# A change to a kernel

A Trainium2 kernel in raw Bass. Each change is traced through the code before it is run; then its result is given, and at the end why.

## The inputs

The reference program's inputs, by name, type and shape:

~~~text
x: float32 [1250, 512]
src: int32 [40000]
dst: int32 [40000]
edge_weight1: float32 [40000, 1]
L0_gnn_eps: float32 [4]
L0_gnn_We: float32 [4, 1, 512]
L0_gnn_be: float32 [4, 512]
L0_gnn_W1: float32 [4, 512, 512]
L0_gnn_b1: float32 [4, 512]
L0_gnn_gamma: float32 [4, 512]
L0_gnn_beta: float32 [4, 512]
L0_gnn_W2: float32 [4, 512, 512]
L0_gnn_b2: float32 [4, 512]
~~~

## The kernel

This version passes the check below. Parts that the changes do not touch are left out, as marked.

~~~python
import numpy as np
import concourse.bass as bass
from concourse import mybir
from contextlib import ExitStack
def gnn_layers(nc, x_pad, src_t, src_late, dst_t, w_t, We, be, W1, W2, b2, vectors, eps, out):
    fp32 = mybir.dt.float32
    bf16 = mybir.dt.bfloat16
    fp32r = mybir.dt.float32r
    i32 = mybir.dt.int32
    ALU = mybir.AluOpType
    ACT = mybir.ActivationFunctionType
    P = 128
    L, D, _ = W1.shape
    C = D // P
    N = out.shape[0]
    BLOCKS = x_pad.shape[0] // P
    T_PAD = src_t.shape[1]
    EDGES = 32 * N
    WIN, RUN, MARGIN = 64, 8, 16
    PAIR = 2 * RUN
    STEP = 2 * PAIR
    T = -(-EDGES // P)
    LAST = T - (BLOCKS - 1) * STEP
    assert T_PAD == BLOCKS * STEP and STEP * P == P * EDGES // N
    QUADS = STEP // 4
    EPS = 1e-05
    TAIL = N - (BLOCKS - 1) * P + MARGIN
    WARM = 4
    GAP = 4
    GUARD = 2 * P
    PLACED = WIN + 2 * MARGIN
    table = nc.dram_tensor("node_table", (N, D), fp32, kind="Internal").ap()
    def quads_of(tiles, pair, sizes, split=RUN):
        ends = np.cumsum(sizes)
        return [[(pair * PAIR + 4 * q + k, pair * PAIR + j, int(j >= split))
                 for k, j in enumerate(tiles[end - size:end])]
                for q, (size, end) in enumerate(zip(sizes, ends))]
    alternating = [k // 2 + RUN * (k % 2) for k in range(PAIR)]
    FULL = quads_of(alternating, 0, [4] * 4) + quads_of(alternating, 1, [4] * 4)
    PARTS = 2
    SHARE = [4, 8, 8, 0, 7, 7, 6, 0]
    FINAL_SHARE = [4, 8, 8, 0, 10, 10, 0, 0]
    assert sum(SHARE[:4]) == sum(SHARE[4:]) == sum(FINAL_SHARE[:4]) == sum(FINAL_SHARE[4:]) == PARTS * BLOCKS
    SHORT = LAST - PAIR
    SPLIT = (SHORT + 1) // 2
    short = [k // 2 + SPLIT * (k % 2) for k in range(SHORT)]
    FINAL = quads_of(alternating, 0, [4] * 4) + quads_of(short, 1, [SHORT - 6, 3, 2, 1], SPLIT)
# ... lines 48 to 51 left out
    STEPS = [FULL] * (BLOCKS - 1) + [FINAL]
    ON_PE = [(quads[3][-1][1], quads[7][-1][1]) for quads in STEPS]
    PE_TILES = 2 * BLOCKS
    LANDINGS = [[16 * sum(tile not in ON_PE[i] for _, tile, _ in quad) for quad in quads]
                for i, quads in enumerate(STEPS)]
    def tiles_of(quads, h):
        tiles = [t for q in quads[4 * h:4 * h + 4] for t in q]
        windows = [[t for t in tiles if t[2] == win] for win in (0, 1)]
        return tiles, [w[0] for w in windows], [w[-1] for w in windows]
    ctx = ExitStack()
    with ctx:
        def sb(name, shape, dt=fp32):
            return ctx.enter_context(nc.sbuf_tensor(name, shape, dt))
        def sem(name):
            return ctx.enter_context(nc.semaphore(name))
        rows = sb("rows", [P, STEP, D])
        onehot = sb("onehot", [P, 2, PAIR, WIN])
        x_now = sb("x_now", [P, BLOCKS, D])
        table_parts = sb("table_parts", [P, PARTS, BLOCKS, D], fp32r)
        src_bc = sb("src_bc", [P, PE_TILES, P], mybir.dt.float16)
        src_cols = sb("src_cols", [P, PE_TILES])
        src_onehot = sb("src_onehot", [P, BLOCKS, P], fp32r)
        hT = sb("hT", [P, C, GUARD - MARGIN + BLOCKS * P])
        W1_sb = sb("W1_sb", [P, C, D])
        W2_sb = rows[:, W2_SLOT:W2_SLOT + C, :]
        b2_bc = sb("b2_bc", [P, D])
        be_bc = sb("be_bc", [P, D])
        We_bc = sb("We_bc", [P, D])
# ... lines 80 to 83 left out
        src_all = sb("src_all", [P, T_PAD], i32)
        def early(c, k, n=T_PAD):
            return hT[:, c, GUARD + k:GUARD + k + n]
        dst_all = early(3, 0).bitcast(i32)
        w_all = early(3, T_PAD)
        rest = early(3, 2 * T_PAD)
        starts = early(2, C * P)
        w_parts = sb("w_parts", [P, T_PAD + STEP, 3], bf16)
        w_parts_cur = sb("w_parts_cur", [P, STEP, 3], bf16)
        onehot_bf = sb("onehot_bf", [P, 2, PAIR, WIN], bf16)
        negw_all = sb("negw_all", [P, T_PAD])
        row_all = sb("row_all", [P, T_PAD])
        local_all = sb("local_all", [P, T_PAD])
        cols = sb("cols", [P, 2 * P])
        part = sb("part", [P, 1])
# ... lines 99 to 101 left out
        place = sb("place", [P, 2 * P])
# ... lines 103 to 107 left out
        ok = sb("ok", [P, 1])
        flag = sb("flag", [1, 1], i32)
        pair_w = sb("pair_w", [P, 3, 3])
        last_pair_w = sb("last_pair_w", [P, 2, 3])
        w_sum = sb("w_sum", [P, BLOCKS])
# ... lines 113 to 129 left out
        src_one = sb("src_one", [P, 1], i32)
        negw_one = sb("negw_one", [P, 1])
        row_one = sb("row_one", [P, 1])
        onehot_block = sb("onehot_block", [P, P])
        def pb(name, shape):
            return ctx.enter_context(nc.psum_tensor(name, shape, fp32))
        We_ps = pb("We_ps", [P, D])
        pair_ps = [pb(f"pair_ps{h}", [P, D]) for h in range(2)]
        uT_ps = pb("uT_ps", [P, C, P])
        h_ps = pb("h_ps", [P, C, P])
        y_ps = [pb(f"y_ps{b}", [P, D]) for b in range(3)]
        cols_ps = y_ps[2][:, P:P + WIN]
        node_ps = y_ps[2][:, 2 * P:2 * P + BLOCKS]
        x_loaded = [sem(f"x_loaded{k}") for k in range(BLOCKS // 2)]
        dst_loaded = sem("dst_loaded")
        w_loaded = sem("w_loaded")
        src_loaded = sem("src_loaded")
# ... lines 147 to 153 left out
        w_onehot_ready = [sem(f"w_onehot_ready{h}") for h in range(2)]
# ... lines 155 to 157 left out
        w_copied = sem("w_copied")
# ... lines 159 to 162 left out
        w_sum_ready = sem("w_sum_ready")
# ... lines 164 to 168 left out
        src_onehot_ready = sem("src_onehot_ready")
# ... lines 170 to 183 left out
        onehot_ready = sem("onehot_ready")
# ... lines 185 to 193 left out
        h_copied = sem("h_copied")
# ... lines 195 to 223 left out
        def y_stage(b):
            return rows[:, b, :]
        def table_stage(b):
            return rows[:, STEP // 2 + b, :]
        def last_h(c):
            return h_ps[:, 0, :] if c == 0 else y_ps[c - 1][:, 0:P]
        SLOW_SUMS = 8
        def real_rows(b):
            lo = MARGIN if b == 0 else 0
            hi = TAIL if b == BLOCKS - 1 else P
            cuts = [lo, hi] if hi % 16 == 0 else [lo, hi - hi % 16, hi]
            return [(a, z, b * P - MARGIN + a) for a, z in zip(cuts, cuts[1:])]
        WRITES = 16 * sum(len(real_rows(b)) for b in range(BLOCKS))
        PARAMS = 16 * 5
        def landed_count(q, l, i):
            of_step = [landings[q] for landings in LANDINGS]
            return sum(of_step) * l + sum(of_step[:i + 1])
        def diag(k, n=1):
            return early(k // (2 * C), k % (2 * C) * P, n * P)
        ORDER = [BLOCKS - 1] + list(range(BLOCKS - 1))
        MORE_WRITES = WRITES + 16 * len(real_rows(ORDER[-1]))
        HALVES = [slice(0, D // 2), slice(D // 2, D)]
        def y_half(h):
            return y_ps[(BLOCKS - 1 + h) % 3][:, HALVES[h]]
        FEW = 2
        GROUPS = [slice(0, FEW), slice(FEW, C)]
        LAG = 4
        AHEAD = 3
        HR_ORDER = [(m, c) for g in GROUPS for m in range(AHEAD) for c in range(C)[g]]
        HR_ORDER += [(m, c) for m in range(AHEAD, BLOCKS) for c in range(C)]
        EARLY = 4
        def hi_part(k):
            b = ORDER[k]
            nc.scalar.copy(table_parts[:, 0, b, :], table_stage(b)).then_inc(hi_ready, 1)
        def lo_part(engine, ops, k, n, ready):
            b = ORDER[k]
            engine.wait_ge(hi_ready, n + k + 1)
            ops.tensor_tensor(table_parts[:, 1, b, :], table_stage(b), table_parts[:, 0, b, :],
                              ALU.subtract).then_inc(ready, 1)
        def wait_alone(engine, semaphore, value):
            engine.wait_ge(semaphore, value)
            engine.sem_inc(waited, 1)
# ... lines 266 to 276 left out
            def write_block(b, part=slice(0, D)):
                for a, z, n in real_rows(b):
                    sp.dma_start(table[n:n + z - a, part], rows[a:z, STEP // 2 + b, part]).then_inc(table_written, 16)
# ... lines 280 to 330 left out
            def gather(l, i):
                for q, quad in enumerate(STEPS[i]):
                    if i == 0 and q == BLOCKS // 4:
                        wait_alone(pool, lo_ready, BLOCKS * (l + 1))
                    wait_alone(pool, quad_summed[q], BLOCKS * l + i + 1)
                    for slot, tile, _ in quad:
                        if tile in ON_PE[i]:
                            continue
                        t = STEP * i + tile
                        nc.gpsimd.indirect_dma_start(
                            rows[:, slot, :], None, table[:, :],
                            bass.IndirectOffsetOnAxis(src_all[:, t:t + 1], 0)).then_inc(landed[q], 16)
# ... lines 343 to 362 left out
        def _(act):
            def move_parts(step, h):
                nc.scalar.copy(w_parts_cur[:, h * PAIR:(h + 1) * PAIR, :],
                               w_parts[:, STEP * step + h * PAIR:STEP * step + (h + 1) * PAIR, :]).then_inc(w_cols_ready[h], 1)
# ... lines 367 to 369 left out
            def keep_consts():
                nc.scalar.copy(cols_ps, cols[:, 0:WIN])
                nc.scalar.copy(node_ps, node[:, :]).then_inc(consts_ready, 1)
            act.wait_ge(iotas, 1)
            keep_consts()
            act.wait_ge(We_loaded, 16)
            nc.scalar.copy(We_ps[:, :], We_bc[:, :]).then_inc(We_ready, 1)
            act.wait_ge(w_parts_ready, 1)
            move_parts(0, 0)
            move_parts(0, 1)
            def copy_w(n, to):
                act.wait_ge(w_summed[0], n + 2)
                act.wait_ge(w_summed[1], n + 2)
                for h in range(2):
                    nc.scalar.mul(to[:, h, :], y_ps[1][:, 3 * h:3 * h + 3], -1.0).then_inc(w_copied, 1)
            copy_w(0, pair_w)
            move_parts(BLOCKS - 1, 0)
            move_parts(BLOCKS - 1, 1)
            act.wait_ge(w_placed, 1)
            nc.scalar.activation(w_sum[:, 0:1], y_ps[1][:, 8:9], ACT.Copy, scale=ok[:, 0:1]).then_inc(w_sum_ready, 1)
            copy_w(1, last_pair_w)
            for k in range(0, PE_TILES, C):
                act.wait_ge(src_spread, k // C + 1)
                nc.scalar.copy(src_bc[:, k:k + C, :].rearrange("q b p -> q (b p)"),
                               y_ps[0][:, :]).then_inc(src_bc_ready, 1)
            for loaded in x_loaded:
                act.wait_ge(loaded, 16)
            act.wait_ge(w_sum_ready, 1)
            def next_w(i):
                act.wait_ge(w_copied, 2 * i + 4)
                nc.scalar.copy(pair_w[:, 2, :], pair_w[:, 1, :]).then_inc(w_shifted, 1)
                act.wait_ge(w_shifted, i + 1)
                if i == BLOCKS - 2:
                    for h in range(2):
                        nc.scalar.copy(pair_w[:, h, :], last_pair_w[:, h, :]).then_inc(w_copied, 1)
                else:
                    copy_w(i + 2, pair_w)
            def keep_w(i):
                act.wait_ge(w_placed, i + 2)
                nc.scalar.copy(w_sum[:, i + 1:i + 2], y_ps[1][:, 8:9]).then_inc(w_sum_ready, 1)
                wait_alone(act, w_sum_ready, i + 2)
            def scale_u(n, i):
                act.wait_ge(block_summed, n + 1)
                nc.scalar.copy(w_sum_cur[:, :], w_sum[:, bass.ds(i, 1)])
                nc.scalar.activation(u[:, :], x_now[:, bass.ds(i, 1), :].rearrange("p o d -> p (o d)"),
                                     ACT.Identity, scale=eps1[:, 0:1]).then_inc(u_scaled, 1)
            def copy_pair(h, n, summed, value):
                act.wait_ge(block_summed, n + 1)
                act.wait_ge(summed, value)
                nc.scalar.copy(pair_sb[:, h, :], pair_ps[h][:, :]).then_inc(pair_copied[h], 1)
            def finish_block(n, i):
                act.wait_ge(block_summed, n + 2)
                act.wait_ge(h_summed, n + 1)
                nc.scalar.copy(uT[:, :, :], uT_ps[:, :, :]).then_inc(uT_copied, 1)
            def finish_h(n, i):
                act.wait_ge(h_summed, n + 2)
                for c in range(C):
                    last = nc.scalar.activation(
                        hT[:, c:c + 1, bass.ds(P * i + GUARD - MARGIN, P)].rearrange("p o n -> p (o n)"),
                        h_ps[:, c, :], ACT.Identity, bias=vec[:, 0, c:c + 1])
                last.then_inc(h_copied, 1)
# ... lines 431 to 474 left out
                def std_of(g):
                    f = GROUPS[g]
                    act.wait_ge(var_ready, C * l + f.stop)
                    nc.scalar.activation(std[:, f], mv[:, f, 1], ACT.Sqrt, bias=eps_col[:, 0:1]).then_inc(std_ready, 1)
                def bn_relu(b, c):
                    at = GUARD - MARGIN + P * b
                    nc.scalar.activation(hT[:, c, at:at + P], hT[:, c, at:at + P], ACT.Relu,
                                         bias=bn_bias[:, c:c + 1], scale=bn_scale[:, c:c + 1]).then_inc(hr_ready, 1)
                def bn_relus(m):
                    for k, (place, c) in enumerate(HR_ORDER):
                        if place == m or m == 0 and place < AHEAD:
                            if k == 0:
                                std_of(0)
                                act.wait_ge(bn_ready, 2 * l + 1)
                            if k == FEW * (AHEAD - 1):
                                std_of(1)
                            if k == FEW * AHEAD:
                                act.wait_ge(bn_ready, 2 * l + 2)
                            bn_relu(ORDER[place], c)
                def prepare_layer():
                    act.wait_ge(We_loaded, 16 * (l + 2))
                    nc.scalar.copy(We_ps[:, :], We_bc[:, :]).then_inc(We_ready, 1)
                relu_places = [0] + list(range(AHEAD, BLOCKS))
                with act.If(l == L - 1):
                    def ln_std_of(k):
                        b = ORDER[k]
                        act.wait_ge(ln_var_ready, k + 1)
                        nc.scalar.activation(ln_std[:, b:b + 1], ln_mv[:, b, 1:2], ACT.Sqrt,
                                             bias=eps_col[:, 0:1]).then_inc(ln_std_ready, 1)
# ... lines 504 to 510 left out
                    def keep_block(k):
                        b = ORDER[k]
                        act.wait_ge(y_added, BLOCKS * l + k + 1)
                        nc.scalar.activation(x_now[:, b, :], y_stage(b), ACT.Relu,
                                             scale=mask[:, b:b + 1]).then_inc(x_updated, 1)
                        act.wait_ge(staged, BLOCKS * (l + 1) + k + 1)
                        hi_part(k)
# ... lines 518 to 530 left out
        def _(dve):
            done = [0]
            def then_wait(ins):
                done[0] += 1
                ins.then_inc(prep, 1)
                dve.wait_ge(prep, done[0])
# ... lines 537 to 544 left out
            dve.wait_ge(dst_loaded, 16)
            then_wait(nc.vector.tensor_scalar(row_all[:, :], dst_all[:, :], float(MARGIN), None, ALU.add))
            dve.wait_ge(iotas, 2)
            then_wait(nc.vector.tensor_tensor(local_all[:, :], row_all[:, :], starts[:, :], ALU.subtract))
            then_wait(nc.vector.tensor_scalar(rest[:, :], local_all[:, :], 0.0, None, ALU.is_lt))
            nc.vector.scalar_tensor_tensor(rest[:, :], local_all[:, :], float(WIN - 1), rest[:, :],
                                           ALU.is_gt, ALU.add, accum_out=bad[:, :]).then_inc(bad_counted, 1)
            dve.wait_ge(bad_summed, 1)
            then_wait(nc.vector.tensor_scalar(ok[:, :], y_ps[2][:, BLOCKS:BLOCKS + 1], 0.0, None, ALU.is_equal))
            nc.vector.tensor_scalar(flag[:, :], ok[0:1, 0:1], 0.0, None, ALU.is_equal).then_inc(flag_ready, 1)
            def make_onehot(i, h, to, ready, tiles=PAIR):
                at = STEP * i + h * PAIR
                nc.vector.tensor_tensor(
                    to[:, h, 0:tiles, :], cols_ps.unsqueeze(1).to_broadcast([P, tiles, WIN]),
                    local_all[:, at:at + tiles].unsqueeze(2).to_broadcast([P, tiles, WIN]),
                    ALU.is_equal).then_inc(ready, 1)
            def make_src_onehot(k):
                nc.vector.tensor_tensor(
                    src_onehot[:, :, :], node_ps.unsqueeze(2).to_broadcast([P, BLOCKS, P]),
                    src_bc[:, k:k + 1, :].to_broadcast([P, BLOCKS, P]),
                    ALU.is_equal).then_inc(src_onehot_ready, 1)
            dve.wait_ge(be_loaded, 16)
            for b in ORDER:
                dve.wait_ge(x_loaded[b // 2], 16)
                nc.vector.tensor_tensor(table_stage(b), x_now[:, b, :], be_bc[:, :], ALU.add).then_inc(staged, 1)
            dve.wait_ge(w_loaded, 16)
            then_wait(nc.vector.tensor_scalar(negw_all[:, :], w_all[:, :], -1.0, None, ALU.mult))
            dve.sem_inc(negw_ready, 1)
            left = negw_all
            for k in range(3):
                then_wait(nc.vector.tensor_copy(w_parts[:, 0:T_PAD, k], left[:, :]))
                if k < 2:
                    then_wait(nc.vector.tensor_tensor(rest[:, :], left[:, :], w_parts[:, 0:T_PAD, k], ALU.subtract))
                    left = rest
            dve.sem_inc(w_parts_ready, 1)
# ... lines 580 to 605 left out
            def w_onehots(n, i):
                for h in range(2):
                    dve.wait_ge(w_summed[h], n + 1)
                    make_onehot(i, h, onehot_bf, w_onehot_ready[h])
            w_onehots(0, 0)
            w_onehots(1, BLOCKS - 1)
            def messages(q, l, i):
                dve.wait_ge(landed[q], landed_count(q, l, i))
                for slot, tile, _ in STEPS[i][q]:
                    t = STEP * i + tile
                    We_of, row = We_ps[:, :], rows[:, slot, :]
                    if tile in ON_PE[i]:
                        dve.wait_ge(tile_gathered, PE_TILES * l + 2 * i + q // 4 + 1)
                        We_of, row = We_bc[:, :], y_ps[0][:, :]
                    last = nc.vector.scalar_tensor_tensor(rows[:, slot, :], We_of, negw_all[:, t:t + 1], row,
                                                          ALU.mult, ALU.max)
                last.then_inc(v_ready[q], 1)
            def finish_u(n, ready):
                dve.wait_ge(u_scaled, n + 1)
                return nc.vector.scalar_tensor_tensor(u[:, :], We_ps[:, :], w_sum_cur[:, 0:1], u[:, :],
                                                      ALU.mult, ALU.add).then_inc(ready, 1)
            def block_stats(n, i):
                dve.wait_ge(h_copied, n + 1)
                for c in range(C):
                    last = nc.vector.bn_stats(stats[:, c, bass.ds(i, 1), :].rearrange("p o s -> p (o s)"),
                                              hT[:, c:c + 1, bass.ds(P * i, P)].rearrange("p o n -> p (o n)"))
                return last
            def late_stats(slot, a, z):
                for c in range(C):
                    last = nc.vector.bn_stats(stats[:, c, slot, :], hT[:, c, a:z])
                return last
            def mean_and_variance(l, c):
                wait_alone(dve, stats_done, C * l + c + 1)
                nc.vector.bn_aggr(mv[:, c, :], stats[:, c, 2:BLOCKS + 2, :].rearrange("p s k -> p (s k)"),
                                  ).then_inc(var_ready, 1)
            def bn_scales(l, g):
                f = GROUPS[g]
                dve.wait_ge(std_ready, 2 * l + g + 1)
                nc.vector.reciprocal(rstd[:, f], std[:, f]).then_inc(bn_chain, 1)
                dve.wait_ge(bn_chain, 3 * (2 * l + g) + 1)
                dve.wait_ge(params_loaded, PARAMS * (l + 1))
                nc.vector.tensor_tensor(bn_scale[:, f], rstd[:, f], vec[:, 1, f], ALU.mult).then_inc(bn_chain, 1)
                dve.wait_ge(bn_chain, 3 * (2 * l + g) + 2)
                nc.vector.tensor_tensor(bn_shift[:, f], mv[:, f, 0], bn_scale[:, f], ALU.mult).then_inc(bn_chain, 1)
                dve.wait_ge(bn_chain, 3 * (2 * l + g) + 3)
                nc.vector.tensor_tensor(bn_bias[:, f], vec[:, 2, f], bn_shift[:, f], ALU.subtract).then_inc(bn_ready, 1)
            def kept_stats(i):
                for c in range(C):
                    last = nc.vector.bn_stats(stats[:, c, i, :], hT[:, c, P * i:P * (i + 1)])
                return last
            def edge_step(l, i):
                n = BLOCKS * l + i
                for h in range(2):
                    dve.wait_ge(quad_summed[4 * h + 3], n + 1)
                    make_onehot(i, h, onehot, onehot_ready, SHORT if i == BLOCKS - 1 and h == 1 else PAIR)
                    for q in range(4 * h, 4 * h + 4):
                        messages(q, l, i)
                        k = 2 * i + h + 1
                        if q in (3, 7) and k < PE_TILES:
                            make_src_onehot(k)
                        if q == 4 and i > 2:
                            dve.wait_ge(h_copied, n)
                            kept_stats(i - 1)
                        if q == 5 and i < BLOCKS - 2:
                            with dve.If(l == 0):
                                w_onehots(i + 2, i + 1)
                        if q == (6 if i < BLOCKS - 1 else 4):
                            finish_u(n, u_ready)
                        if q == 6 and i == BLOCKS - 1:
                            dve.wait_ge(h_copied, n + 1)
                            kept_stats(i)
                            late_stats(BLOCKS, GUARD + (BLOCKS - 2) * P, GUARD - MARGIN + (BLOCKS - 1) * P)
            dve.wait_ge(src_bc_ready, PE_TILES // C)
            dve.wait_ge(flag_ready, 1)
            slow = dve.value_load(flag[0:1, 0:1], min_val=0, max_val=1)
            with dve.Fori(0, L) as l:
# ... lines 682 to 685 left out
                wait_alone(dve, consts_ready, l + 1)
                with dve.If(slow == 0):
                    make_src_onehot(0)
                    for i in range(BLOCKS):
                        edge_step(l, i)
                    for c in range(C):
                        if c < C - 1:
# ... lines 693 to 695 left out
                        nc.vector.tensor_scalar(
                            hT[:, c, GUARD - MARGIN + (BLOCKS - 1) * P:GUARD - MARGIN + BLOCKS * P], last_h(c),
                            vec[:, 0, c:c + 1], None, ALU.add).then_inc(h_part_copied if c < C - 1 else h_copied, 1)
                        if c < C - 1:
                            dve.wait_ge(h_part_copied, (C - 1) * l + c + 1)
                        else:
                            dve.wait_ge(h_copied, BLOCKS * l + BLOCKS + 1)
                        if c == FEW:
                            bn_scales(l, 0)
# ... lines 705 to 708 left out
                with dve.Else():
# ... lines 710 to 715 left out
                    with dve.Fori(0, T) as t:
# ... lines 717 to 723 left out
                        for b in range(BLOCKS):
                            m = BLOCKS * (T * l + t) + b
                            dve.wait_ge(slow_chain, k0 + 2 + b)
                            nc.vector.tensor_scalar(onehot_block[:, :], cols[:, 0:P], float(P * b), row_one[:, 0:1],
                                                    ALU.add, ALU.is_equal).then_inc(slow_onehot, 1)
                            dve.wait_ge(slow_summed, m + 1)
                            nc.vector.tensor_tensor(sums[:, b, :], sums[:, b, :], y_ps[0][:, :],
# ... lines 731 to 749 left out
                def add_b2(k, b):
                    dve.wait_ge(y_summed, BLOCKS * l + k + 1)
                    nc.vector.tensor_tensor(y_stage(b), y_ps[k % 3][:, :], b2_bc[:, :], ALU.add).then_inc(y_added, 1)
                    dve.wait_ge(y_added, BLOCKS * l + k + 1)
                def add_b2_half(b, h):
                    summed, added = (half_summed, half_added) if h == 0 else (y_summed, y_added)
                    count = l + 1 if h == 0 else BLOCKS * (l + 1)
                    dve.wait_ge(summed, count)
                    nc.vector.tensor_tensor(y_stage(b)[:, HALVES[h]], y_half(h), b2_bc[:, HALVES[h]],
                                            ALU.add).then_inc(added, 1)
                    dve.wait_ge(added, count)
                with dve.If(l == L - 1):
                    def ln_second(k, b):
                        dve.wait_ge(ln_std_ready, k + 1)
                        nc.vector.reciprocal(ln_rstd[:, b:b + 1], ln_std[:, b:b + 1]).then_inc(ln_scaled, 1)
                        dve.wait_ge(ln_scaled, k + 1)
                        nc.vector.tensor_scalar(y_stage(b), table_stage(b), ln_mv[:, b, 0:1], ln_rstd[:, b:b + 1],
                                                ALU.subtract, ALU.mult).then_inc(ln_ready, 1)
# ... lines 768 to 801 left out
        def _(pe):
            pe.wait_ge(bad_counted, 1)
            nc.tensor.matmul(y_ps[2][:, BLOCKS:BLOCKS + 1], ones[:, :], bad[:, :],
                             start=True, stop=True).then_inc(bad_summed, 1)
            def sum_w(quads, n, kept=None):
                if kept is not None:
                    pe.wait_ge(w_sum_ready, kept)
                    pe.wait_ge(w_copied, 2 * n)
                for h in range(2):
                    pe.wait_ge(w_onehot_ready[h], n + 1)
                    pe.wait_ge(w_cols_ready[h], n + 1)
                    tiles, firsts, lasts = tiles_of(quads, h)
                    for t in tiles:
                        _, tile, win = t
                        last = nc.tensor.matmul(y_ps[1][WIN * win:WIN * (win + 1), 3 * h:3 * h + 3],
                                                onehot_bf[:, h, tile - h * PAIR, :], w_parts_cur[:, tile, :],
                                                start=t in firsts, stop=t in lasts)
                    last.then_inc(w_summed[h], 1)
            placements = [(k, m, at) for k in range(3) for m, at in enumerate((WIN, 0, P))]
            def place_w(n, some):
                pe.wait_ge(w_copied, 2 * n + 2)
                for k, m, at in some:
                    last = nc.tensor.matmul(y_ps[1][:, 8:9], place[:, at:at + P], pair_w[:, m, k:k + 1],
                                            start=(k, m) == (0, 0), stop=(k, m) == (2, 2))
                if some[-1] == placements[-1]:
                    last.then_inc(w_placed, 1)
            def spread_src(k):
                if k:
                    pe.wait_ge(src_bc_ready, k)
                nc.tensor.matmul(y_ps[0][:, :], ones[:, :], diag(C * k, C),
                                 start=True, stop=True).then_inc(src_spread, 1)
            sum_w(FULL, 0)
            pe.wait_ge(masks_ready, 1)
# ... lines 835 to 840 left out
            def sum_quad(q, l, i):
                h, quad = q // 4, STEPS[i][q]
                _, firsts, lasts = tiles_of(STEPS[i], h)
                pe.wait_ge(v_ready[q], BLOCKS * l + i + 1)
                for t in quad:
                    slot, tile, win = t
                    last = nc.tensor.matmul(pair_ps[h][WIN * win:WIN * (win + 1), :],
                                            onehot[:, h, tile - h * PAIR, :], rows[:, slot, :],
                                            start=t in firsts, stop=t in lasts)
                last.then_inc(quad_summed[q], 1)
            def edge_step(l, i):
                n = BLOCKS * l + i
                final = i == BLOCKS - 1
                for q in range(QUADS):
                    if q % 4 == 0:
                        pe.wait_ge(pair_copied[q // 4], n + 1)
                        pe.wait_ge(onehot_ready, 2 * n + q // 4 + 1)
                    sum_quad(q, l, i)
                    if 0 < i:
                        if q == 0:
                            open_block(n - 1, l, i - 1, True)
                            add_first_pair(n - 1)
                        if q == 1:
                            with pe.If(l == 0):
                                place_w(i + 1, placements)
                        if q == (1 if final else 2):
                            close_block(n - 1)
                        if q == 3:
                            product_h(n - 1, l)
                    gather_share(q, l, i, FINAL_SHARE if final else SHARE)
                    if q == 5 and final:
                        open_block(n, l, i, True)
                        add_first_pair(n)
                    if q == 6 and i < BLOCKS - 2:
                        with pe.If(l == 0):
                            sum_w(FULL, i + 2, i + 1)
            def gather_share(q, l, i, share):
                products = [(part, b) for part in range(PARTS) for b in range(BLOCKS)]
                start = sum(share[q // 4 * 4:q])
                if start == 0:
                    pe.wait_ge(src_onehot_ready, PE_TILES * l + 2 * i + q // 4 + 1)
                    if i == 0:
                        pe.wait_ge(early_lo_ready, EARLY)
                        pe.wait_ge(lo_ready, BLOCKS * (l + 1))
                for m in range(start, start + share[q]):
                    part, b = products[m]
                    last = nc.tensor.matmul(y_ps[0][:, :], src_onehot[:, b, :], table_parts[:, part, b, :],
                                            start=(m == 0), stop=(m == len(products) - 1))
                if share[q] and start + share[q] == len(products):
                    last.then_inc(tile_gathered, 1)
            def open_block(n, l, i, pairs):
                pe.wait_ge(u_ready, n + 1)
                pe.wait_ge(uT_copied, n + 1)
                chunks = [slice(c * P, (c + 1) * P) for c in range(C)]
                for c, f in enumerate(chunks):
                    last = nc.tensor.matmul(uT_ps[:, c, :], u[:, f], ident[:, :], start=(c == 0),
                                            stop=not pairs, skip_group_check=True)
                if not pairs:
                    last.then_inc(block_summed, 1)
                    return
                pe.wait_ge(carry_cleared, l + 1)
                pe.wait_ge(carry_copied, (BLOCKS - 1) * l + i + 1)
                for c, f in enumerate(chunks):
                    nc.tensor.matmul(uT_ps[:, c, 0:PLACED - WIN], carry[:, f], place[:, P:WIN + PLACED],
                                     start=False, stop=False, skip_group_check=True)
            def add_first_pair(n):
                pe.wait_ge(pair_copied[0], n + 2)
                for c in range(C):
                    f = slice(c * P, (c + 1) * P)
                    nc.tensor.matmul(uT_ps[:, c, 0:PLACED], pair_sb[:, 0, f], place[:, WIN:WIN + PLACED],
                                     start=False, stop=False, skip_group_check=True)
            def close_block(n):
                pe.wait_ge(pair_copied[1], n + 2)
                for c in range(C):
                    last = nc.tensor.matmul(uT_ps[:, c, WIN:P], pair_sb[:, 1, c * P:(c + 1) * P],
                                            place[:, WIN:P], start=False, stop=True, skip_group_check=True)
                last.then_inc(block_summed, 1)
            def product_h(n, l, apart=False):
                pe.wait_ge(params_loaded, PARAMS * (l + 1))
                pe.wait_ge(uT_copied, n + 2)
                pe.wait_ge(h_copied, n + 1)
                for c in range(C):
                    for k in range(C):
                        last = nc.tensor.matmul(last_h(c) if apart else h_ps[:, c, :],
                                                W1_sb[:, k, c * P:(c + 1) * P], uT[:, k, :],
                                                start=(k == 0), stop=(k == C - 1))
                    if c == C - 1:
                        last.then_inc(h_summed, 1)
                    elif apart:
                        last.then_inc(h_part_summed, 1)
            def idle_products(to, times):
                for _ in range(times):
                    nc.tensor.matmul(to, onehot_bf[:, 0, 0:2, :].rearrange("p t n -> p (t n)"),
                                     onehot_bf[:, 1, 0:8, :].rearrange("p t n -> p (t n)"), start=True, stop=True)
            pe.wait_ge(flag_ready, 1)
            slow = pe.value_load(flag[0:1, 0:1], min_val=0, max_val=1)
            with pe.Fori(0, L) as l:
                with pe.If(slow == 0):
                    for i in range(BLOCKS):
                        edge_step(l, i)
                    idle_products(y_ps[0][:, :], GAP)
                    close_block(BLOCKS * l + i)
                    idle_products(y_ps[0][:, :], GAP)
                    product_h(BLOCKS * l + i, l, apart=True)
                with pe.Else():
                    with pe.Fori(0, T) as t:
                        for b in range(BLOCKS):
                            pe.wait_ge(slow_onehot, BLOCKS * (T * l + t) + b + 1)
                            nc.tensor.matmul(y_ps[0][:, :], onehot_block[:, :], rows[:, 1, :],
                                             start=True, stop=True).then_inc(slow_summed, 1)
                    with pe.Fori(0, BLOCKS) as i:
                        open_block(BLOCKS * l + i, l, i, False)
# ... lines 953 to 955 left out
                for k, (m, c) in enumerate(HR_ORDER[:-C]):
                    if m < 3 and c == 0:
                        if m + 1 < C - 1:
                            pe.wait_ge(h_part_copied, (C - 1) * l + m + 2)
                        else:
                            pe.wait_ge(h_copied, BLOCKS * (l + 1) + 1)
                    if m < AHEAD:
                        pe.wait_ge(hr_ready, C * BLOCKS * l + k + 1)
# ... lines 964 to 982 left out
def kernel(**inputs):
    import concourse.bacc as bacc
    from concourse.bass_utils import run_bass_kernel_spmd
    P, STEP, MARGIN = 128, 32, 16
    x = np.asarray(inputs["x"])
    N, D = x.shape
# ... lines 989 to 991 left out
    def padded(a, size, fill, before=0):
        out = np.full((size,) + a.shape[1:], fill, a.dtype)
        out[before:before + a.shape[0]] = a
        return out
    def by_tile(a, fill):
        return np.ascontiguousarray(padded(a, edges, fill).reshape(-1, P).T)
    We, be, W1, b1, gamma, beta, W2, b2, eps = (
        np.asarray(inputs["L0_gnn_" + k]) for k in ("We", "be", "W1", "b1", "gamma", "beta", "W2", "b2", "eps"))
    L = W1.shape[0]
# ... lines 1001 to 1015 left out
    args = [nc.dram_tensor(name, a.shape, mybir.dt.from_np(a.dtype), kind="ExternalInput").ap()
            for name, a in arrays.items()]
    out = nc.dram_tensor("out", (N, D), mybir.dt.float32, kind="ExternalOutput").ap()
# ... lines 1019 to 1022 left out
~~~

## The check

Each version is built for the chip and then run in the instruction-level simulator with its race detector on. The run must end, and the outputs must be finite and agree with the reference within bounds. A version can fail by a data race, a semaphore race, a deadlock, NaN or inf, wrong values, a read of memory that it has not written, or a refusal by the build. The simulator fills memory that was never written with NaN and refuses most reads of bytes that still belong to an earlier tile. The race detector takes semaphore waits and drains, with what follows from them, as order. Queue order serves between TensorE's matmuls and transposes, except in the row-tile case below; on another engine it does not order a compute instruction's write after an earlier compute instruction's read, whatever the distance. It also counts as data races, when nothing orders them, two engines on one PSUM bank and 32-partition quadrant, reads included; two matmuls from different row tiles of one tiling mode into one bank and quadrant; and two Pool instructions in which different Q7 cores both read or both write the same 16 partitions, the cores being counted from each operand's start partition. A wait on an engine's compute instruction covers its earlier compute instructions. Most reads of SBUF or PSUM bytes last written under another tensor's name are refused, padding included.

## Change 1, to the kernel above

~~~diff
--- before.py
+++ after.py
@@ -38,9 +38,7 @@
     alternating = [k // 2 + RUN * (k % 2) for k in range(PAIR)]
     FULL = quads_of(alternating, 0, [4] * 4) + quads_of(alternating, 1, [4] * 4)
     PARTS = 2
-    SHARE = [4, 8, 8, 0, 7, 7, 6, 0]
-    FINAL_SHARE = [4, 8, 8, 0, 10, 10, 0, 0]
-    assert sum(SHARE[:4]) == sum(SHARE[4:]) == sum(FINAL_SHARE[:4]) == sum(FINAL_SHARE[4:]) == PARTS * BLOCKS
+    PRODUCTS = [(part, b) for part in range(PARTS) for b in range(BLOCKS)]
     SHORT = LAST - PAIR
     SPLIT = (SHORT + 1) // 2
     short = [k // 2 + SPLIT * (k % 2) for k in range(SHORT)]
@@ -52,6 +50,12 @@
     STEPS = [FULL] * (BLOCKS - 1) + [FINAL]
     ON_PE = [(quads[3][-1][1], quads[7][-1][1]) for quads in STEPS]
     PE_TILES = 2 * BLOCKS
+    def shares_of(i, q):
+        quarter = len(PRODUCTS) // 4
+        if i == 0 and q < 4:
+            k, m = q // 2, q % 2
+            return k, PRODUCTS[2 * quarter * m:2 * quarter * (m + 1)]
+        return 2 * i + 1 + q // 4, PRODUCTS[quarter * (q % 4):quarter * (q % 4 + 1)]
     LANDINGS = [[16 * sum(tile not in ON_PE[i] for _, tile, _ in quad) for quad in quads]
                 for i, quads in enumerate(STEPS)]
     def tiles_of(quads, h):
@@ -70,7 +74,7 @@
         table_parts = sb("table_parts", [P, PARTS, BLOCKS, D], fp32r)
         src_bc = sb("src_bc", [P, PE_TILES, P], mybir.dt.float16)
         src_cols = sb("src_cols", [P, PE_TILES])
-        src_onehot = sb("src_onehot", [P, BLOCKS, P], fp32r)
+        src_onehot = sb("src_onehot", [P, 2, BLOCKS, P], fp32r)
         hT = sb("hT", [P, C, GUARD - MARGIN + BLOCKS * P])
         W1_sb = sb("W1_sb", [P, C, D])
         W2_sb = rows[:, W2_SLOT:W2_SLOT + C, :]
@@ -90,7 +94,9 @@
         starts = early(2, C * P)
         w_parts = sb("w_parts", [P, T_PAD + STEP, 3], bf16)
         w_parts_cur = sb("w_parts_cur", [P, STEP, 3], bf16)
-        onehot_bf = sb("onehot_bf", [P, 2, PAIR, WIN], bf16)
+        def onehot_bf(h, j):
+            late = hT[:, 2 * h + j, GUARD - MARGIN + (BLOCKS - 2) * P:GUARD - MARGIN + BLOCKS * P]
+            return late.bitcast(bf16).rearrange("p (t n) -> p t n", n=WIN)
         negw_all = sb("negw_all", [P, T_PAD])
         row_all = sb("row_all", [P, T_PAD])
         local_all = sb("local_all", [P, T_PAD])
@@ -130,7 +136,7 @@
         src_one = sb("src_one", [P, 1], i32)
         negw_one = sb("negw_one", [P, 1])
         row_one = sb("row_one", [P, 1])
-        onehot_block = sb("onehot_block", [P, P])
+        onehot_block = rows[:, 2, 0:P]
         def pb(name, shape):
             return ctx.enter_context(nc.psum_tensor(name, shape, fp32))
         We_ps = pb("We_ps", [P, D])
@@ -140,6 +146,8 @@
         y_ps = [pb(f"y_ps{b}", [P, D]) for b in range(3)]
         cols_ps = y_ps[2][:, P:P + WIN]
         node_ps = y_ps[2][:, 2 * P:2 * P + BLOCKS]
+        w_ps = h_ps[:, 0, 0:6]
+        w_sum_ps = h_ps[:, 0, 8:9]
         x_loaded = [sem(f"x_loaded{k}") for k in range(BLOCKS // 2)]
         dst_loaded = sem("dst_loaded")
         w_loaded = sem("w_loaded")
@@ -381,12 +389,12 @@
                 act.wait_ge(w_summed[0], n + 2)
                 act.wait_ge(w_summed[1], n + 2)
                 for h in range(2):
-                    nc.scalar.mul(to[:, h, :], y_ps[1][:, 3 * h:3 * h + 3], -1.0).then_inc(w_copied, 1)
+                    nc.scalar.mul(to[:, h, :], w_ps[:, 3 * h:3 * h + 3], -1.0).then_inc(w_copied, 1)
             copy_w(0, pair_w)
             move_parts(BLOCKS - 1, 0)
             move_parts(BLOCKS - 1, 1)
             act.wait_ge(w_placed, 1)
-            nc.scalar.activation(w_sum[:, 0:1], y_ps[1][:, 8:9], ACT.Copy, scale=ok[:, 0:1]).then_inc(w_sum_ready, 1)
+            nc.scalar.activation(w_sum[:, 0:1], w_sum_ps, ACT.Copy, scale=ok[:, 0:1]).then_inc(w_sum_ready, 1)
             copy_w(1, last_pair_w)
             for k in range(0, PE_TILES, C):
                 act.wait_ge(src_spread, k // C + 1)
@@ -406,7 +414,7 @@
                     copy_w(i + 2, pair_w)
             def keep_w(i):
                 act.wait_ge(w_placed, i + 2)
-                nc.scalar.copy(w_sum[:, i + 1:i + 2], y_ps[1][:, 8:9]).then_inc(w_sum_ready, 1)
+                nc.scalar.copy(w_sum[:, i + 1:i + 2], w_sum_ps).then_inc(w_sum_ready, 1)
                 wait_alone(act, w_sum_ready, i + 2)
             def scale_u(n, i):
                 act.wait_ge(block_summed, n + 1)
@@ -552,15 +560,13 @@
             dve.wait_ge(bad_summed, 1)
             then_wait(nc.vector.tensor_scalar(ok[:, :], y_ps[2][:, BLOCKS:BLOCKS + 1], 0.0, None, ALU.is_equal))
             nc.vector.tensor_scalar(flag[:, :], ok[0:1, 0:1], 0.0, None, ALU.is_equal).then_inc(flag_ready, 1)
-            def make_onehot(i, h, to, ready, tiles=PAIR):
-                at = STEP * i + h * PAIR
-                nc.vector.tensor_tensor(
-                    to[:, h, 0:tiles, :], cols_ps.unsqueeze(1).to_broadcast([P, tiles, WIN]),
-                    local_all[:, at:at + tiles].unsqueeze(2).to_broadcast([P, tiles, WIN]),
-                    ALU.is_equal).then_inc(ready, 1)
+            def make_onehot(to, at, tiles):
+                return nc.vector.tensor_tensor(
+                    to, cols_ps.unsqueeze(1).to_broadcast([P, tiles, WIN]),
+                    local_all[:, at:at + tiles].unsqueeze(2).to_broadcast([P, tiles, WIN]), ALU.is_equal)
             def make_src_onehot(k):
                 nc.vector.tensor_tensor(
-                    src_onehot[:, :, :], node_ps.unsqueeze(2).to_broadcast([P, BLOCKS, P]),
+                    src_onehot[:, k % 2, :, :], node_ps.unsqueeze(2).to_broadcast([P, BLOCKS, P]),
                     src_bc[:, k:k + 1, :].to_broadcast([P, BLOCKS, P]),
                     ALU.is_equal).then_inc(src_onehot_ready, 1)
             dve.wait_ge(be_loaded, 16)
@@ -606,7 +612,9 @@
             def w_onehots(n, i):
                 for h in range(2):
                     dve.wait_ge(w_summed[h], n + 1)
-                    make_onehot(i, h, onehot_bf, w_onehot_ready[h])
+                    for j in range(2):
+                        last = make_onehot(onehot_bf(h, j), STEP * i + h * PAIR + j * RUN, RUN)
+                    last.then_inc(w_onehot_ready[h], 1)
             w_onehots(0, 0)
             w_onehots(1, BLOCKS - 1)
             def messages(q, l, i):
@@ -616,7 +624,7 @@
                     We_of, row = We_ps[:, :], rows[:, slot, :]
                     if tile in ON_PE[i]:
                         dve.wait_ge(tile_gathered, PE_TILES * l + 2 * i + q // 4 + 1)
-                        We_of, row = We_bc[:, :], y_ps[0][:, :]
+                        We_of, row = We_bc[:, :], y_ps[q // 4][:, :]
                     last = nc.vector.scalar_tensor_tensor(rows[:, slot, :], We_of, negw_all[:, t:t + 1], row,
                                                           ALU.mult, ALU.max)
                 last.then_inc(v_ready[q], 1)
@@ -657,10 +665,11 @@
                 n = BLOCKS * l + i
                 for h in range(2):
                     dve.wait_ge(quad_summed[4 * h + 3], n + 1)
-                    make_onehot(i, h, onehot, onehot_ready, SHORT if i == BLOCKS - 1 and h == 1 else PAIR)
+                    tiles = SHORT if i == BLOCKS - 1 and h == 1 else PAIR
+                    make_onehot(onehot[:, h, 0:tiles, :], STEP * i + h * PAIR, tiles).then_inc(onehot_ready, 1)
                     for q in range(4 * h, 4 * h + 4):
                         messages(q, l, i)
-                        k = 2 * i + h + 1
+                        k = 2 * i + h + 2
                         if q in (3, 7) and k < PE_TILES:
                             make_src_onehot(k)
                         if q == 4 and i > 2:
@@ -686,6 +695,7 @@
                 wait_alone(dve, consts_ready, l + 1)
                 with dve.If(slow == 0):
                     make_src_onehot(0)
+                    make_src_onehot(1)
                     for i in range(BLOCKS):
                         edge_step(l, i)
                     for c in range(C):
@@ -724,7 +734,7 @@
                         for b in range(BLOCKS):
                             m = BLOCKS * (T * l + t) + b
                             dve.wait_ge(slow_chain, k0 + 2 + b)
-                            nc.vector.tensor_scalar(onehot_block[:, :], cols[:, 0:P], float(P * b), row_one[:, 0:1],
+                            nc.vector.tensor_scalar(onehot_block, cols[:, 0:P], float(P * b), row_one[:, 0:1],
                                                     ALU.add, ALU.is_equal).then_inc(slow_onehot, 1)
                             dve.wait_ge(slow_summed, m + 1)
                             nc.vector.tensor_tensor(sums[:, b, :], sums[:, b, :], y_ps[0][:, :],
@@ -807,21 +817,24 @@
                 if kept is not None:
                     pe.wait_ge(w_sum_ready, kept)
                     pe.wait_ge(w_copied, 2 * n)
+                    if n > 1:
+                        pe.wait_ge(h_copied, n - 1)
                 for h in range(2):
                     pe.wait_ge(w_onehot_ready[h], n + 1)
                     pe.wait_ge(w_cols_ready[h], n + 1)
                     tiles, firsts, lasts = tiles_of(quads, h)
                     for t in tiles:
                         _, tile, win = t
-                        last = nc.tensor.matmul(y_ps[1][WIN * win:WIN * (win + 1), 3 * h:3 * h + 3],
-                                                onehot_bf[:, h, tile - h * PAIR, :], w_parts_cur[:, tile, :],
+                        j = tile - h * PAIR
+                        last = nc.tensor.matmul(w_ps[WIN * win:WIN * (win + 1), 3 * h:3 * h + 3],
+                                                onehot_bf(h, j // RUN)[:, j % RUN, :], w_parts_cur[:, tile, :],
                                                 start=t in firsts, stop=t in lasts)
                     last.then_inc(w_summed[h], 1)
             placements = [(k, m, at) for k in range(3) for m, at in enumerate((WIN, 0, P))]
             def place_w(n, some):
                 pe.wait_ge(w_copied, 2 * n + 2)
                 for k, m, at in some:
-                    last = nc.tensor.matmul(y_ps[1][:, 8:9], place[:, at:at + P], pair_w[:, m, k:k + 1],
+                    last = nc.tensor.matmul(w_sum_ps, place[:, at:at + P], pair_w[:, m, k:k + 1],
                                             start=(k, m) == (0, 0), stop=(k, m) == (2, 2))
                 if some[-1] == placements[-1]:
                     last.then_inc(w_placed, 1)
@@ -866,27 +879,27 @@
                         if q == (1 if final else 2):
                             close_block(n - 1)
                         if q == 3:
-                            product_h(n - 1, l)
-                    gather_share(q, l, i, FINAL_SHARE if final else SHARE)
+                            product_h(n - 1, l, i - 1)
+                    gather_share(q, l, i)
                     if q == 5 and final:
                         open_block(n, l, i, True)
                         add_first_pair(n)
                     if q == 6 and i < BLOCKS - 2:
                         with pe.If(l == 0):
                             sum_w(FULL, i + 2, i + 1)
-            def gather_share(q, l, i, share):
-                products = [(part, b) for part in range(PARTS) for b in range(BLOCKS)]
-                start = sum(share[q // 4 * 4:q])
-                if start == 0:
-                    pe.wait_ge(src_onehot_ready, PE_TILES * l + 2 * i + q // 4 + 1)
-                    if i == 0:
+            def gather_share(q, l, i):
+                k, products = shares_of(i, q)
+                if k >= PE_TILES:
+                    return
+                if products[0] == PRODUCTS[0]:
+                    pe.wait_ge(src_onehot_ready, PE_TILES * l + k + 1)
+                    if k == 0:
                         pe.wait_ge(early_lo_ready, EARLY)
                         pe.wait_ge(lo_ready, BLOCKS * (l + 1))
-                for m in range(start, start + share[q]):
-                    part, b = products[m]
-                    last = nc.tensor.matmul(y_ps[0][:, :], src_onehot[:, b, :], table_parts[:, part, b, :],
-                                            start=(m == 0), stop=(m == len(products) - 1))
-                if share[q] and start + share[q] == len(products):
+                for part, b in products:
+                    last = nc.tensor.matmul(y_ps[k % 2][:, :], src_onehot[:, k % 2, b, :], table_parts[:, part, b, :],
+                                            start=(part, b) == PRODUCTS[0], stop=(part, b) == PRODUCTS[-1])
+                if products[-1] == PRODUCTS[-1]:
                     last.then_inc(tile_gathered, 1)
             def open_block(n, l, i, pairs):
                 pe.wait_ge(u_ready, n + 1)
@@ -915,10 +928,12 @@
                     last = nc.tensor.matmul(uT_ps[:, c, WIN:P], pair_sb[:, 1, c * P:(c + 1) * P],
                                             place[:, WIN:P], start=False, stop=True, skip_group_check=True)
                 last.then_inc(block_summed, 1)
-            def product_h(n, l, apart=False):
+            def product_h(n, l, i=None, apart=False):
                 pe.wait_ge(params_loaded, PARAMS * (l + 1))
                 pe.wait_ge(uT_copied, n + 2)
                 pe.wait_ge(h_copied, n + 1)
+                if i is not None:
+                    pe.wait_ge(w_sum_ready, min(i + 2, BLOCKS))
                 for c in range(C):
                     for k in range(C):
                         last = nc.tensor.matmul(last_h(c) if apart else h_ps[:, c, :],
@@ -930,8 +945,7 @@
                         last.then_inc(h_part_summed, 1)
             def idle_products(to, times):
                 for _ in range(times):
-                    nc.tensor.matmul(to, onehot_bf[:, 0, 0:2, :].rearrange("p t n -> p (t n)"),
-                                     onehot_bf[:, 1, 0:8, :].rearrange("p t n -> p (t n)"), start=True, stop=True)
+                    nc.tensor.matmul(to, src_onehot[:, 0, 0, :], table_parts[:, 0, 0, :], start=True, stop=True)
             pe.wait_ge(flag_ready, 1)
             slow = pe.value_load(flag[0:1, 0:1], min_val=0, max_val=1)
             with pe.Fori(0, L) as l:
@@ -941,12 +955,12 @@
                     idle_products(y_ps[0][:, :], GAP)
                     close_block(BLOCKS * l + i)
                     idle_products(y_ps[0][:, :], GAP)
-                    product_h(BLOCKS * l + i, l, apart=True)
+                    product_h(BLOCKS * l + i, l, i, apart=True)
                 with pe.Else():
                     with pe.Fori(0, T) as t:
                         for b in range(BLOCKS):
                             pe.wait_ge(slow_onehot, BLOCKS * (T * l + t) + b + 1)
-                            nc.tensor.matmul(y_ps[0][:, :], onehot_block[:, :], rows[:, 1, :],
+                            nc.tensor.matmul(y_ps[0][:, :], onehot_block, rows[:, 1, :],
                                              start=True, stop=True).then_inc(slow_summed, 1)
                     with pe.Fori(0, BLOCKS) as i:
                         open_block(BLOCKS * l + i, l, i, False)
~~~

### Trace

1. Hunks in order.
 - SHARE and FINAL_SHARE become PRODUCTS. `shares_of` gives tile k and its products.
 - `src_onehot` gets two slots.
 - `onehot_bf` moves into the end of `hT`. `onehot_block` moves into `rows[:, 2, 0:P]`.
 - `w_ps` and `w_sum_ps` move from bank y_ps[1] to bank h_ps. `copy_w`, the first w_sum and `keep_w` follow.
 - `make_onehot` takes a destination. `make_src_onehot` writes slot k % 2. `w_onehots` writes two halves per h.
 - `messages` reads `y_ps[q // 4]`. DVE builds one-hot k two tiles ahead.
 - `sum_w` gains a wait on h_copied. `place_w` changes bank. `gather_share` writes y_ps[k % 2].
 - `product_h` gains a wait on w_sum_ready. `idle_products` takes new operands. The slow path follows `onehot_block`.

2. Sizes. The removed assert gives PARTS * BLOCKS = 4+8+8+0 = 20, so BLOCKS = 10, PE_TILES = 20 and T_PAD = 320. `early(3, ...)` needs C >= 4, and `uT_ps` [P, C, P] in one 2 KiB bank needs C <= 4. So C = 4 and D = 512. `hT` has 256 - 16 + 1280 = 1520 columns per chunk.

3. `shares_of`, with quarter = 5.
 - i=0: q0,q1 give k=0 (10+10), q2,q3 give k=1, and q4..q7 give k=2 (5 each).
 - i=1: k=3, then k=4. i=5: k=11, then 12.
 - i=9: k=19, then k=20, which returns.
 Each of tiles 0..19 gets all 20 products, with start on the first and stop on the last.

4. Can DVE wait for a tile that PE gathers too late? At i=0, q=3 DVE wants tile_gathered 1, given at PE's q1. At q=7 it wants 2, given at q3. At i=1, q=3 it wants 3, given at i=0 q7. At i=9, q=7 it wants 20, given at i=9 q3. The one-hot of k=2i+2 is made after `messages(3)`, and PE needs it at q4. That of k=2i+1 is made at q7 of step i-1, and PE needs it at q0. There is no cycle here.

5. Is a slot reused early? DVE writes src_onehot slot 0 for k=2 after its wait on tile 0's gather, and slot 1 for k=3 after tile 1's. PE starts k=2 in y_ps[0] after `sum_quad(4)`, which comes after v_ready[3], and DVE's read of tile 0 precedes that increment. PE starts k=3 in y_ps[1] after v_ready[7]. In the next layer, lo_ready >= 10(l+1) follows every y_added, so y_ps[1] is free. Both rings hold.

6. Bank h_ps. `sum_w(FULL, i+2, i+1)` now waits h_copied >= i+1. `product_h(0)` expects one initial h_copied, so `finish_h(i-1)` brings it to i+1, which is the block PE put in h_ps at q3. At i=0 it asks for 1. `place_w(i+1)` waits w_copied >= 2i+4, after ACT's read of w_ps. The new wait in `product_h` asks w_sum_ready >= i+1 at step i: `place_w` at q1 gives w_placed = i+1, and `keep_w(i-1)` gives w_sum_ready = i+1. At the end min(11, 10) = 10. Column 8 and the six w columns are whole groups one after another on PE, so a `start` clears bits only of closed groups.

7. Could that new wait deadlock? It would if ACT runs `finish_h(i-1)` before `keep_w(i-1)`. ACT's loop body is left out. The same lines decide whether `finish_h(7)` precedes `next_w(8)`, which orders `place_w(10)` after the read of h_ps. Both stay unproved.

8. `idle_products` multiplies `src_onehot[:, 0, 0, :]` by `table_parts[:, 0, 0, :]`: both fp32r, 128 by 512 columns, one bank. On the fast path both were written earlier, and DVE and ACT rewrite them only after y results that PE issues after the printed idle products. The printed calls are safe.

9. Space. src_onehot grows by 5120 bytes; onehot_bf frees 4096 and onehot_block 512. Net growth is 512 bytes per partition. The total cannot be formed, as several buffers are left out.

10. `onehot_bf(h, j)` covers `hT[:, 2*h+j, 1264:1520]`: 256 fp32 = 512 bf16 = 8 tiles of 64, so the shape fits. What else lives there? dst_all, w_all and rest in chunk 3 end at 256+960 = 1216. `starts` is chunk 2, columns 768..1088. These are clear.

11. `diag(k, n)` is `early(k // 8, k % 8 * 128, n * 128)`. For k=7 that is chunk 0, columns 256+896 = 1152 up to 1280. For k=15 it is the same range in chunk 1. The one-hots start at 1264, so columns 1264..1279 of chunks 0 and 1 belong to both: the last 16 columns of diag(7) and of diag(15), against `onehot_bf(0, 0)` and `onehot_bf(0, 1)`.

12. Do the lifetimes keep them apart? `spread_src(1)` reads diag(4..7) and waits src_bc_ready >= 1. ACT gives that after `copy_w(1, last_pair_w)`, which needs w_summed >= 3, hence the second `sum_w` and both `w_onehots(0, 0)` and `w_onehots(1, BLOCKS - 1)`. So diag(7) is read after both one-hot writes. Both survive only if its writer waits for the second `sum_w` to finish with `onehot_bf(0, 0)`.

13. Who writes diag? The lines are left out. No printed ACT line does, and DVE's text is printed from `def w_onehots` to the layer loop with no such write. If DVE writes it in the lines before, `w_onehots` overwrites 16 columns and the source numbers of 16 edges in each of tiles 7 and 15 become sums of one-hot bit patterns: finite wrong values. If Pool writes it, nothing printed orders that write with DVE's one-hot write or PE's read of it. Before the change the two were separate tensors, so no such wait was required.

14. Later one-hots: `w_onehots(9, 8)` at i=7 and `sum_w` at q6 end before ACT writes block 8 at column 1264, since `copy_w` waits for w_summed. `kept_stats` up to that point reads below 1024. The later uses close.

15. Weighing. The ring of two tiles and the waits on h_ps hold as far as printed. The overlap at columns 1264..1279 is a fact of the printed indices, and only a hidden wait by diag's writer could save it. With Pool as writer a race is met first; with DVE as writer the values go wrong. The race is forecast because the detector acts before any comparison. The residual doubt is the hidden writer and its waits.

Verdict before the run: it fails with a data race (chance of passing: 35 in 100).

### Result

The version failed with a data race.

~~~text
RaceCondition: Single-core race (core 0)
WRITE(hT) without proper synchronization with prior op WRITE(hT) which is DVE instruction #44, but this WRITE is only synchronized with DVE instructions through #36.
Prior Instruction I-2241 : DVE TensorScalarPtr out=[dt.float32@hT_set+1152:[[6080, 128], [1, 128]]] in=[dt.float32@ident_set:[[128, 128], [1, 128]], dt.float32@src_cols_set+7:[[20, 128], [1, 1]]] op0=AluOpType.mult reverse0=False op1=AluOpType.bypass reverse1=False apply_transpose=False is_tensor_scalar_addr=False is_scalar_tensor_tensor=False is_tensor_tensor_scan=False negate_second_output=False 
Current Instruction I-2272 : DVE TensorTensor wait:S[w_summed0]>=1 out=[dt.bfloat16@hT_set+2528:[[12160, 128], [1, 512]]] in=[dt.float32@y_ps2_set+128:[[512, 128], [0, 8], [1, 64]], dt.float32@local_all_set:[[320, 128], [1, 8], [0, 64]]] op=AluOpType.is_equal 
~~~

## Trying a fix

Step 11 found the overlap. I-2241 writes `diag(7)`, columns 1152 to 1279 of `hT` chunk 0; I-2272 writes `onehot_bf(0, 0)` from bf16 column 2528, or 1264. Waiting would still destroy `diag(7)`; the halves need disjoint columns, as does step 11's `diag(15)` overlap.

~~~diff
--- before.py
+++ after.py
@@ -95,6 +95,8 @@
         w_parts = sb("w_parts", [P, T_PAD + STEP, 3], bf16)
         w_parts_cur = sb("w_parts_cur", [P, STEP, 3], bf16)
+        HOT = [RUN - 1, RUN + 1]
         def onehot_bf(h, j):
-            late = hT[:, 2 * h + j, GUARD - MARGIN + (BLOCKS - 2) * P:GUARD - MARGIN + BLOCKS * P]
+            end = GUARD - MARGIN + BLOCKS * P
+            late = hT[:, 2 * j + h, end - HOT[j] * WIN // 2:end]
             return late.bitcast(bf16).rearrange("p (t n) -> p t n", n=WIN)
         negw_all = sb("negw_all", [P, T_PAD])
@@ -614,5 +616,5 @@
                     dve.wait_ge(w_summed[h], n + 1)
                     for j in range(2):
-                        last = make_onehot(onehot_bf(h, j), STEP * i + h * PAIR + j * RUN, RUN)
+                        last = make_onehot(onehot_bf(h, j), STEP * i + h * PAIR + j * HOT[0], HOT[j])
                     last.then_inc(w_onehot_ready[h], 1)
             w_onehots(0, 0)
@@ -827,6 +829,7 @@
                         _, tile, win = t
                         j = tile - h * PAIR
+                        late = int(j >= HOT[0])
                         last = nc.tensor.matmul(w_ps[WIN * win:WIN * (win + 1), 3 * h:3 * h + 3],
-                                                onehot_bf(h, j // RUN)[:, j % RUN, :], w_parts_cur[:, tile, :],
+                                                onehot_bf(h, late)[:, j - late * HOT[0], :], w_parts_cur[:, tile, :],
                                                 start=t in firsts, stop=t in lasts)
                     last.then_inc(w_summed[h], 1)
~~~

Seven tiles fill columns 1296 to 1519 of chunks 0 and 1, past `diag`, which ends at 1280. Nine fill 1232 to 1519 of chunks 2 and 3, past 1088 and 1216. Block 7 now reaches them, but its `product_h` follows the last `sum_w` on PE. No space is added. Left-out users of `hT`, ACT's order in step 7 and left-out `idle_products` calls remain the risk. Chance of passing: 62 in 100.

The patched version passed the check.

The run confirms that disjoint columns close the overlap; the `diag(15)` half was not tested alone, and the patched version was not run on a chip. The patch cures the fault without adding a wait, and the one-hots stay in `hT`. It gives up the even split into eights. The try's "Waiting would still destroy `diag(7)`" holds for a wait placed before `w_onehots`; by step 12, a `diag(7)` written only after the second `sum_w` has finished would survive without disjoint columns. The forecast's doubts about left-out lines met no failure in this run.

## Why change 1 failed

The rule is the check's: between compute instructions, only waits and drains, with what follows from them, are order, apart from queue order, which serves only between TensorE's matmuls and transposes, except between two matmuls from different row tiles of one tiling mode into one bank and quadrant. Two DVE writes to the same bytes therefore need a wait or a drain between them. Before the change `onehot_bf` was a tensor of its own, so these two writes shared no bytes.

The values would be wrong on a chip (not run). By the printed code, `spread_src(1)` reads `diag(7)` after both `w_onehots` calls, so its tail is one-hot data by then, even if DVE completes its writes in order.

The trace in hindsight. Steps 11 and 12 decided it: the shared columns, and a read of `diag(7)` after both one-hot writes. Step 13 left the writer open between DVE and Pool; the message settles it as DVE. Step 15 then says "With Pool as writer a race is met first; with DVE as writer the values go wrong". Its second half is false of the check: DVE makes both writes, and the race was raised before any values were compared. Step 13's branch for DVE likewise names only wrong values and misses the race between two DVE writes. The overlap was the true cause, while the stated route to the race was wrong. Step 6's "whole groups one after another" is inexact: the groups of the two windows interleave in `sum_w`, and its conclusion holds because they lie in different quadrants. Step 7's doubts about ACT's left-out loop were beyond the failing run, which stopped earlier; the patched version leaves those lines alone and met neither the deadlock nor the race feared there.

To carry over. When a buffer is moved into a part of another tensor thought to be free, compute the first and last column of every view there, helper functions included. Where columns are shared, check that the old data is read for the last time before the new write, and look for a wait or a drain between the accesses, even where one engine other than TensorE makes both.
